# A change to a kernel

A Trainium2 kernel in raw Bass for eight cores. Each change is traced through the code before it is run; then its result is given, and at the end why.

## The inputs

The reference program's inputs, by name, type and shape, before any split over the cores:

~~~text
L0_attn_u: float32 [8, 1024, 512]
L0_attn_in_w: float32 [512, 1536]
L0_attn_in_b: float32 [1536]
L0_attn_short_w: float32 [1536, 3]
L0_attn_short_b: float32 [1536]
L0_attn_mlp_w1: float32 [3, 64]
L0_attn_mlp_b1: float32 [64]
L0_attn_mlp_w2: float32 [64, 64]
L0_attn_mlp_b2: float32 [64]
L0_attn_mlp_w3: float32 [64, 64]
L0_attn_mlp_b3: float32 [64]
L0_attn_mlp_wo: float32 [64, 512]
L0_attn_freq: float32 [1, 64]
L0_attn_filt_bias: float32 [512]
L0_attn_out_w: float32 [512, 512]
L0_attn_out_b: float32 [512]
L0_ffn_router_w: float32 [16, 512]
L0_ffn_router_b: float32 [16]
L0_ffn_w1: float32 [2048, 512]
L0_ffn_b1: float32 [2048]
L0_ffn_w2: float32 [512, 2048]
L0_ffn_b2: float32 [512]
~~~

## The kernel

This version passes the check below. Parts that the changes do not touch are left out, as marked.

~~~python
from contextlib import ExitStack
import numpy as np
import concourse.bass as bass
from concourse import mybir
F32 = mybir.dt.float32
F16 = mybir.dt.float16
ALU = mybir.AluOpType
ACT = mybir.ActivationFunctionType
AX_X = mybir.AxisListType.X
P = 128
NCORES, L, D = 8, 1024, 512
NI, FILT = 3 * D, 64
KD = D // P
NG = D // P
NJ = NI // P
NT = L // P
HF = 512
NCH, NTT = L // HF, HF // P
HID, NE, TOPK = 2048, 16, 4
EPS = 1e-5
NHALF, W = 2, D // 2
GH = NG // NHALF
NPOS = 8
NPAIR = NPOS // 2
FREQ = (0, 2, 4, 6, 1, 3, 5, 7)
# ... lines 26 to 32 stand in the diff
    with ctx:
        def sb(name, offset, shape, dt):
            return nc.alloc_sbuf_tensor_at(name, shape, dt, offset=offset)
        def sem(name):
            return ctx.enter_context(nc.semaphore(name))
        def wait(eng, s, n):
            if n > 0:
                eng.wait_ge(s, n)
        K = 1024
        XS = 384
        XT = XS + 16 * K
        INW = XT + 16 * K
        R56 = INW + 24 * K
        FM = R56 + 24 * K + 64
        IM = FM + 12800
        KH = IM + 12800
        X0 = KH + 34 * K
        KS = X0 + 16 * K
# ... lines 51 to 66 left out
        x0 = sb("x0", X0, [P, NG, L], F32)
# ... lines 68 to 81 left out
        t_m = sb("t_m", IM, [P, 10, W], F32)
        prod_even, prod_odd, prod_1 = ([sb(f"{n}_{k}", at + 4 * K * k, [P, 2, 2, W], F32) for k in range(2)]
                                       for n, at in (("prod_even", VX), ("prod_odd", VX + 8 * K), ("prod_1", X0 + 8 * K)))
        y32 = [sb(f"y32_{i}", KS + 4 * K * i, [P, 2, 2, W], F32) for i in range(2)]
        y_at = (R56, ZHL)
        yh = [sb(f"yh{h}", y_at[h], [P, NPOS, 2, W], F16) for h in range(NHALF)]
        yl = [sb(f"yl{h}", y_at[h] + 8 * K, [P, NPOS, 2, W], F16) for h in range(NHALF)]
        iv = [sb(f"iv{h}", (Z32, KS)[h], [P, NPOS, 2, GH, P], F32) for h in range(NHALF)]
        e_t = sb("e_t", XS, [P, 12, W], F32)
# ... lines 91 to 102 stand in the diff
        ht_lo = [sb(f"ht_lo{m}", X0 + 8 * K * m + 4 * K, [P, KD, HF], F16) for m in range(NCH)]
        NHB = 4
        hid_hi = [sb(f"hid_hi{i}", KS + 2 * K * i, [P, HF], F16) for i in range(NHB)]
        hid_lo = [sb(f"hid_lo{i}", KS + 2 * K * i + K, [P, HF], F16) for i in range(NHB)]
        xn2 = [sb(f"xn2_{i}", KS + 8 * K + 2 * K * i, [P, D], F32) for i in range(2)]
        relu = [sb(f"relu{i}", (KS + 12 * K, XS + 12 * K)[i], [P, HF], F32) for i in range(2)]
        rw_f = sb("rw_f", KS + 14 * K, [P, KD, NE], F32)
# ... lines 110 to 123 stand in the diff
        up_last = [sb(f"up_last{i}", XT + 4 * K * i, [P, L], F32) for i in range(2)]
        assert small <= 224 * K, small
        consts = tables["consts"]
        cuts = np.cumsum((0, P, NJ, 3 * NJ, NJ, 4))
        ident, in_b, short_w, short_b, mlp_v = (consts[:, i:j] for i, j in zip(cuts[:-1], cuts[1:]))
# ... lines 129 to 141 stand in the diff
        inw_in = [sem(f"inw_in{k}") for k in range(KD)]
        eps_d, pad0, tabs = sem("eps_d"), sem("pad0"), sem("tabs")
        st_d, ag_d, sd_d, rs_d, nm_d, xn_d, go = (sem(n) for n in ("st_d", "ag_d", "sd_d", "rs_d", "nm_d", "xn_d", "go"))
        xt_t, xt_h, xt_l = sem("xt_t"), sem("xt_h"), sem("xt_l")
        sw_set = sem("sw_set")
        inw_s, inw_h, inw_l = sem("inw_s"), sem("inw_h"), sem("inw_l")
        f_mm, f_dve, f_sin, k_mm, k_tap, k_fb = (sem(n) for n in ("f_mm", "f_dve", "f_sin", "k_mm", "k_tap", "k_fb"))
        up_mm, up_ev, cv_1, cv_2, vx_p, vx_t, xs_ev = (sem(n) for n in ("up_mm", "up_ev", "cv_1", "cv_2", "vx_p", "vx_t",
                                                                      "xs_ev"))
        bf_d, bf_p = sem("bf_d"), sem("bf_p")
# ... lines 152 to 171 stand in the diff
            return up[s] if s in (2, 3) else up[s % 2]
        def prod(i):
            return prod_1 if i == 1 else (prod_even, prod_odd)[i % 2]
        def up_bank(s):
            return 0 if s == NJ - 1 else 2 + 2 * (s % 2)
# ... lines 177 to 212 stand in the diff
        def tile_at(what, e):
            t, rest = divmod(e - PLAN[what], 2)
            return t if 0 <= t < NTT and not rest else None
        block = ctx.enter_context(nc.Block())
        @block.sync
        def _(sp):
            for t in range(NT):
                sp.dma_start(x_sb[:, t, :], a["x"][t * P:(t + 1) * P, :]).then_inc(x_in[t], 16)
            for k in range(KD):
                sp.dma_start(inw_f[:, k, :], a["in_w"][k * P:(k + 1) * P, :]).then_inc(inw_in[k], 16)
            sp.dma_start(decay[:, :, :], a["decay"].rearrange("(j p) c -> p j c", p=P)).then_inc(decay_in, 16)
            sp.dma_start(fwd_hi[:, :, :], a["fwd_hi"]).then_inc(fwd_in, 16)
# ... lines 225 to 257 stand in the diff
                sp.wait_ge(o_d, (m * NE + NE - 1) * NTT + t + 1)
                sp.dma_start(out[n * P:(n + 1) * P, :], xres[:, n, :]).then_inc(o_st, 16)
            sp.wait_ge(o_st, 16 * NT)
        @block.tensor
        def _(pe):
            mm = nc.tensor.matmul
            def mm3(o, s, m, start, stop):
                mm(o, s[0], m[0], start=start, stop=False)
                mm(o, s[0], m[1], start=False, stop=False)
                return mm(o, s[1], m[0], start=False, stop=stop)
            def filter_layer(n):
                if n:
                    pe.wait_ge(f_sin, n)
                for c in range(2):
                    cs = slice(FILT * c, FILT * (c + 1))
                    if n == 0:
                        last = mm(bank(6)[cs, :], fw1[:, :], zt[:, c * HF:(c + 1) * HF], start=True, stop=True)
                    else:
                        last = mm(bank(6)[cs, :], (fw2, fw3)[n - 1][cs, :], f_h[cs, :], start=True, stop=True)
                last.then_inc(f_mm, 1)
            def transpose_x(t):
# ... lines 279 to 284 left out
                for k in range(KD):
                    last = nc.tensor.transpose(bank(X_BANK[t])[:, k * P:(k + 1) * P], xn[t % 4][:, k * P:(k + 1) * P],
                                               ident[:, :])
                last.then_inc(xt_t, 1)
            def project_part(s, k, halves=range(2)):
                j, b = ORDER[s], up_bank(s)
                js = slice(j * P, (j + 1) * P)
                for c in halves:
                    cs = slice(c * HF, (c + 1) * HF)
                    last = mm3(bank(b + c), (inw_hi[:, k, js], inw_lo[:, k, js]), (xt_hi[:, k, cs], xt_lo[:, k, cs]),
# ... lines 295 to 310 left out
            def transpose_vx(h, r):
# ... lines 312 to 316 left out
                for j in range(4):
                    for g in range(GH):
                        at = pair_bank(r) * HF + j * W + g * P
                        last = nc.tensor.transpose(ps[:, at:at + P],
                                                   vx[:, GH * h + g, (4 * r + j) * P:(4 * r + j + 1) * P], ident[:, :])
                last.then_inc(vx_t, 1)
            def forward(n):
# ... lines 324 to 326 left out
                if n < 2 * NPAIR + 2:
                    wait(pe, k_ev, n - 1)
                else:
                    pe.wait_ge(pt_d, n - 2 * NPAIR - 1)
# ... lines 331 to 340 left out
                for i in range(2):
                    pos = 2 * p + i
                    for ri in range(2):
                        o = bank(pair_bank(n) + i)[:, ri * W:(ri + 1) * W]
                        for src in range(2):
                            at = ((0, 1), (2, 3))[ri][src] if pos == 0 else 1 + 3 * pos + ((0, 1), (1, 2))[ri][src]
                            last = mm3(o, (fwd_hi[:, at, :], fwd_lo[:, at, :]),
                                       (z_hi[:, pos, src, :], z_lo[:, pos, src, :]), src == 0, src == 1)
                last.then_inc(fw_mm, 1)
            def inverse(i):
                h, c, gi = i // 4, i // 2 % 2, i % 2
                pe.wait_ge(y_l, NPAIR * h + 2 * c + 2)
                pe.wait_ge(y_h, NPAIR * h + 2 * c + 2)
                wait(pe, iv_ev, i - 1)
                if i == 0:
                    pe.wait_ge(up_ev, NJ - 1)
                b = 2 + 2 * (i % 2)
                cs = slice(gi * P, (gi + 1) * P)
                for k in range(4):
# ... lines 360 to 366 stand in the diff
                last.then_inc(iv_mm, 1)
            pe.wait_ge(filt_in, 16 * 3)
            filter_layer(0)
# ... lines 370 to 414 left out
            for n in range(3 * NPAIR + 2, 4 * NPAIR):
                forward(n)
            pe.wait_ge(inv_in, 32)
            inverse(0)
            for i in range(1, 5):
                inverse(i)
# ... lines 421 to 435 stand in the diff
                n = m * NTT + t
                pe.wait_ge(xn_2, n + 1)
                if b == B_XT:
                    wait(pe, ht_h, n)
                    wait(pe, ht_l, n)
                    pe.wait_ge(x1_d, NT)
                else:
                    pe.wait_ge(x1_d, t + 1)
                for k in range(KD):
                    last = nc.tensor.transpose(bank(b)[:, k * P:(k + 1) * P], xn2[t % 2][:, k * P:(k + 1) * P],
                                               ident[:, :])
                last.then_inc(ht_t, 1)
            def route(m):
                pe.wait_ge(ht_h, (m + 1) * NTT)
                pe.wait_ge(ht_l, (m + 1) * NTT)
                for t in range(NTT):
                    ts = slice(t * P, (t + 1) * P)
                    for k in range(KD):
                        last = mm3(bank(B_RO[m])[:, t * NE:(t + 1) * NE], (ht_hi[m][:, k, ts], ht_lo[m][:, k, ts]),
                                   (rw_hi[:, k, :], rw_lo[:, k, :]), k == 0, k == KD - 1)
                last.then_inc(ro_mm, 1)
            def mlp_in(n, first=0, end=NTT):
                m, e = divmod(n, NE)
# ... lines 459 to 465 stand in the diff
                    pe.wait_ge(ht_h, m * NTT + end)
                    pe.wait_ge(ht_l, m * NTT + end)
                for k in range(KD):
                    last = mm3(bank(B_HID[n % 3])[:, ts], (w1_hi[:, k, es], w1_lo[:, k, es]),
                               (ht_hi[m][:, k, ts], ht_lo[m][:, k, ts]), k == 0, k == KD - 1)
                if end == NTT:
                    last.then_inc(f1, 1)
            def mlp_out(n):
                e = n % NE
# ... lines 475 to 481 stand in the diff
                i = n % NHB
                for t in range(NTT):
                    ts = slice(t * P, (t + 1) * P)
                    wait(pe, o_d, (n - 1) * NTT + t + 1 if n else 0)
                    mm3(bank(B_ACC + t), (hid_hi[i][:, ts], hid_lo[i][:, ts]), (w2_hi[:, e, :], w2_lo[:, e, :]),
                        True, True).then_inc(f2, 1)
            pe.wait_ge(iv_ev, 2 * NG)
            pe.wait_ge(up_ev, NJ)
# ... lines 490 to 514 stand in the diff
            out_chunk(1, range(NG - 1, NG))
            mlp_in(0, 0, 2)
            for t in range(2, NTT):
# ... lines 518 to 536 left out
        def _(act):
            fn = nc.scalar.activation
# ... lines 539 to 542 left out
            def norm_x(t):
                act.wait_ge(nm_d, t // 4 + 1)
                wait(act, xt_t, t - 3)
                fn(xn[t % 4][:, :], x_sb[:, t, :], ACT.Identity, bias=tables["shift"][:, t:t + 1],
                   scale=tables["rstd"][:, t:t + 1]).then_inc(xn_d, 1)
# ... lines 548 to 557 left out
            def evacuate(s):
                j = ORDER[s]
                src = bank(up_bank(s), 2)
                act.wait_ge(up_mm, s + 1)
                if s < NJ - 1:
                    if s >= 4:
                        act.wait_ge(cv_2, s - 3 if s < 6 else s - 1)
                    fn(up_of(s)[:, :], src, ACT.Identity, bias=in_b[:, j:j + 1], scale=1.0 / SW)
                else:
                    act.wait_ge(up_mm, NJ)
                    for k in range(2):
                        fn(up_last[k][:, :], src, ACT.Identity, bias=tap_bias[k][:, j:j + 1],
                           scale=tap_scale[k][:, j:j + 1])
                g = j % NG
                if j < NG:
                    act.wait_ge(k_tap, NT)
                    if g == NG // 2:
                        act.wait_ge(py_d, 2)
                    acc = x0[:, g, :]
                else:
                    wait(act, vx_p, g - 1)
                    acc = (acc_x1, acc_v)[j // NG - 1][g % 2][:, :]
                fn(acc, src, ACT.Identity, bias=t1_bias[:, j:j + 1], scale=t1_scale[:, j:j + 1]).then_inc(up_ev, 1)
# ... lines 581 to 586 left out
            def split_z(tr, odd):
                act.wait_ge(bf_d, ND * tr + (ND - 3 if odd else ND))
                wait(act, fw_mm, NPAIR * (tr - 1) + 2 + 2 * odd if tr else 0)
                ps_ = slice(4 * odd, 4 * odd + 4)
                fn(z_hi[:, ps_, :, :], z32[:, ps_, :, :], ACT.Copy).then_inc((z_he, z_ho)[odd], 1)
            def take_k(n):
                h, p = divmod(n, NPAIR)
                act.wait_ge(fw_mm, n + 1)
                if n == NPAIR - 1:
                    act.wait_ge(cv_2, 4)
# ... lines 597 to 599 left out
            def split_y(i):
                h, p = divmod(i, NPAIR)
                act.wait_ge(py_d, i + 1)
                if i == 0:
                    act.wait_ge(vx_p, NG)
                if h:
                    act.wait_ge(fw_mm, 3 * NPAIR + p + 1)
                fn(yh[h][:, 2 * p:2 * p + 2, :, :], y32[i % 2][:, :, :, :], ACT.Copy).then_inc(y_h, 1)
            def take_iv(i):
                h, c, gi = i // 4, i // 2 % 2, i % 2
                act.wait_ge(iv_mm, i + 1)
                if h == 0:
                    act.wait_ge(z_le, 4)
                    act.wait_ge(z_lo_, 4)
                else:
# ... lines 615 to 627 stand in the diff
                act.wait_ge(w_in[at], 16 * turn)
                fn(staged(i), staged(i), ACT.Copy, scale=SW).then_inc(w_s, 1)
                act.wait_ge(w_s, i + 1)
                fn(piece_parts(i)[0], staged(i), ACT.Copy).then_inc(w_h, 1)
# ... lines 632 to 635 left out
            act.dma_start(b1[:, :], a["b1"]).then_inc(b1_in, 16)
# ... lines 637 to 657 left out
            act.wait_ge(inw_l, KD)
# ... lines 659 to 690 left out
            evacuate(10)
            split_y(4)
            take_iv(0)
            split_y(5)
            take_iv(1)
            split_y(6)
            take_iv(2)
# ... lines 698 to 715 stand in the diff
                    .then_inc(ht_h, 1)
            def hidden(n):
                act.wait_ge(f1, n + 1)
                wait(act, h_l, n - 1)
                fn(relu[n % 2][:, :], bank(B_HID[n % 3]), ACT.Relu, bias=b1[:, n % NE:n % NE + 1]).then_inc(h_r, 1)
                act.wait_ge(h_r, n + 1)
                wait(act, f2, (n - NHB + 1) * NTT)
                fn(hid_hi[n % NHB][:, :], relu[n % 2][:, :], ACT.Copy).then_inc(h_h, 1)
            act.wait_ge(sm_in, 16 * 3)
            fn(rw_hi[:, :, :], rw_f[:, :, :], ACT.Copy, scale=SW).then_inc(rw_h, 1)
# ... lines 726 to 750 left out
        def _(dve):
            v = nc.vector
            tt, stt = v.tensor_tensor, v.scalar_tensor_tensor
# ... lines 754 to 818 left out
            def butterfly(tr, between=None):
                at = ND * tr
# ... lines 821 to 825 left out
                ends = t_m[:, 6:10, :].rearrange("p (r s) w -> p s r w", r=2)
                at_2, at_6 = FREQ.index(2), FREQ.index(6)
                f73 = slice(FREQ.index(7), FREQ.index(1), -2)
                def done(inst):
                    inst.then_inc(bf_d, 1)
# ... lines 831 to 853 left out
                A, B = t_ab[:, 0:4, :], t_ab[:, 4:8, :]
# ... lines 855 to 869 left out
            def multiply(i):
# ... lines 871 to 882 left out
                for k in range(2):
                    spec = spec_k[:, 2 * p:2 * p + 2, k:k + 1, hs].to_broadcast([P, 2, 2, W])
                    last = tt(prod(i)[k][:, :, :, :], x, spec, ALU.mult)
                    last.then_inc(pt_1, 1)
                dve.wait_ge(pt_1, 2 * i + 2)
                if p == 0:
                    last = tt(prod(i)[0][0:1, 0, 1, :], x[0:1, 0, 1, :], nyq_k[0:1, hs], ALU.mult)
# ... lines 890 to 910 left out
            for j in range(NT):
# ... lines 912 to 928 left out
                if j == 5:
                    dve.wait_ge(tabs, 4)
                    taps_w = short_w.rearrange("p (j k) -> p k j", k=3)
                    for k, shift in enumerate((1, 0)):
                        v.tensor_scalar(tap_scale[k][:, :], taps_w[:, shift, :], 1.0 / SW, None, ALU.mult).then_inc(tabs, 1)
# ... lines 934 to 944 left out
            v.tensor_scalar(b1[:, :], b1[:, :], SW, None, ALU.mult).then_inc(b1_s, 1)
# ... lines 946 to 967 left out
            split_y(5)
            short_conv(10)
            split_y(6)
# ... lines 971 to 1051 stand in the diff
            def norm_h(m, t):
                n = m * NTT + t
                wait(dve, ht_t, n - 1)
                v.tensor_scalar(xn2[t % 2][:, :], xres[:, n, :], mv2[:, 2 * n:2 * n + 1], rs2_t[:, n:n + 1],
                                ALU.subtract, ALU.mult).then_inc(xn_2, 1)
# ... lines 1057 to 1061 left out
            def top4(m):
                def by_tile(x):
                    return x[:, :].rearrange("p (t e) -> p t e", t=NTT)
                at = 6 * m
                dve.wait_ge(ro_mm, m + 1)
                stt(lg[:, :], bank(B_RO[m])[:, 0:NTT * NE], 1.0 / SW, rb[:, :], ALU.mult, ALU.add).then_inc(ro_ev, 1)
                dve.wait_ge(ro_ev, m + 1)
                dve.sem_inc(go, 1)
                for t in range(NTT):
                    last = v.max(top8[:, 8 * t:8 * t + 8], lg[:, t * NE:(t + 1) * NE])
                last.then_inc(tk, 1)
                dve.wait_ge(tk, at + 1)
                fourth = top8[:, :].rearrange("p (t e) -> p t e", t=NTT)[:, :, TOPK - 1:TOPK].to_broadcast([P, NTT, NE])
                tt(by_tile(above), by_tile(lg), fourth, ALU.is_gt)
                tt(by_tile(equal), by_tile(lg), fourth, ALU.is_equal).then_inc(tk, 1)
                dve.wait_ge(tk, at + 2)
                v.tensor_reduce(n_above[:, :], by_tile(above), AX_X, ALU.add)
                v.tensor_tensor_scan(rank[:, :], restart[:, :], equal[:, :], 0.0, ALU.mult, ALU.add).then_inc(tk, 1)
                dve.wait_ge(tk, at + 3)
                tt(by_tile(rank), by_tile(rank), n_above[:, :].unsqueeze(2).to_broadcast([P, NTT, NE]), ALU.add) \
                    .then_inc(tk, 1)
                dve.wait_ge(tk, at + 4)
                stt(rank[:, :], rank[:, :], float(TOPK), equal[:, :], ALU.is_le, ALU.mult).then_inc(tk, 1)
                dve.wait_ge(tk, at + 5)
                tt(above[:, :], rank[:, :], above[:, :], ALU.add).then_inc(tk, 1)
                dve.wait_ge(tk, at + 6)
                v.tensor_scalar(pick[m][:, :], above[:, :], 1.0 / (SW * SW), None, ALU.mult).then_inc(pk_d, 1)
# ... lines 1089 to 1091 left out
            def add_block(n):
# ... lines 1093 to 1095 left out
                for t in range(NTT):
                    x1 = xres[:, m * NTT + t, :]
# ... lines 1098 to 1103 left out
            first, second = slice(0, 2), slice(2, NTT)
# ... lines 1105 to 1154 left out
        def _(pool):
            g_ = nc.gpsimd
            tt, stt = g_.tensor_tensor, g_.scalar_tensor_tensor
# ... lines 1158 to 1162 left out
            def butterfly(tr):
                at = NP_ * tr
                x = (ks, ks, xs, xs)[tr][:, tr % 2, :, :]
                A, B = t_ab[:, 0:4, :], t_ab[:, 4:8, :]
                def done(inst):
                    inst.then_inc(bf_p, 1)
# ... lines 1169 to 1174 left out
                wait(pool, bf_d, ND * tr)
                done(tt(A, x[:, 0:4, :], x[:, 4:8, :], ALU.add))
                done(tt(B, x[:, 0:4, :], x[:, 4:8, :], ALU.subtract))
                pool.wait_ge(bf_p, at + 1)
                wait(pool, z_le, tr)
                done(tt(t_c[:, :, :], A[:, 0:2, :], A[:, 2:4, :], ALU.add))
                done(tt(z32[:, FREQ.index(4), :, :], A[:, 0:2, :], A[:, 2:4, :], ALU.subtract))
                pool.wait_ge(bf_p, at + 4)
# ... lines 1183 to 1186 left out
            def last_conv():
                acc = x0[:, NG - 1, :]
                pool.wait_ge(up_ev, NJ)
                tt(acc[:, 1:], acc[:, 1:], up_last[0][:, 0:L - 1], ALU.add).then_inc(cv_1, 1)
                pool.wait_ge(cv_1, NJ)
                tt(acc[:, 2:], acc[:, 2:], up_last[1][:, 0:L - 2], ALU.add).then_inc(cv_2, 1)
            def split_z(tr):
                pool.wait_ge(z_ho, tr + 1)
                wait(pool, fw_mm, NPAIR * tr if tr else 0)
                tt(z_lo[:, 4:8, :, :], z32[:, 4:8, :, :], z_hi[:, 4:8, :, :], ALU.subtract).then_inc(z_lo_, 1)
            def combine(i):
                kr, ki = prod(i)
                pool.wait_ge(pt_d, i + 1)
                if i == 0:
                    pool.wait_ge(bf_d, 3 * ND)
                wait(pool, y_l, i - 1)
# ... lines 1203 to 1237 stand in the diff
                tt(inw_f[:, k, :], inw_f[:, k, :], sw[:, :].to_broadcast([P, NI]), ALU.mult).then_inc(inw_s, 1)
            def split_inw(k):
                pool.wait_ge(inw_h, k + 1)
                tt(inw_lo[:, k, :], inw_f[:, k, :], inw_hi[:, k, :], ALU.subtract).then_inc(inw_l, 1)
            for k in range(KD - 1):
# ... lines 1243 to 1257 left out
            butterfly(3)
            combine(0)
            combine(1)
# ... lines 1261 to 1282 stand in the diff
            split_w(EARLY_W)
            for n in range(NTT):
                add_b2(n)
            for i in range(EARLY_W + 1, READY_W):
                split_w(i)
            for e in range(NE):
                if READY_W + e < NW:
                    split_w(READY_W + e)
# ... lines 1291 to 1294 left out
def layouts(x):
    def cols(v, n):
        return v.reshape(n, P).T
    mlp_v = np.stack([x["L0_attn_mlp_b1"], x["L0_attn_mlp_b2"], x["L0_attn_mlp_b3"],
                      x["L0_attn_freq"].reshape(FILT)], axis=1)
    fw = np.concatenate([x["L0_attn_mlp_w2"], x["L0_attn_mlp_w3"], x["L0_attn_mlp_wo"]], axis=1)
    return {
        "zt_w1": np.concatenate([position_features(), x["L0_attn_mlp_w1"]], axis=1),
        "in_w": x["L0_attn_in_w"],
        "filt_b": x["L0_attn_filt_bias"].reshape(1, D),
        "consts": np.concatenate([np.eye(P, dtype=np.float32), cols(x["L0_attn_in_b"], NJ),
                                  x["L0_attn_short_w"].reshape(NJ, P, 3).transpose(1, 0, 2).reshape(P, 3 * NJ),
# ... lines 1307 to 1313 stand in the diff
        "b1": cols(x["L0_ffn_b1"], NE),
        "w2t": x["L0_ffn_w2"].T,
        "b2": x["L0_ffn_b2"],
# ... lines 1317 to 1320 left out
def transform_matrices():
    q = np.arange(P)
    fwd, inv = [], []
    p = np.arange(P // 2)
    a0 = 2 * np.pi * np.outer(q, 16 * p) / 2048
    a8 = 2 * np.pi * np.outer(q, 8 + 16 * p) / 2048
    none = np.zeros((P, P // 2))
    s0 = -np.sin(a0)
    s0[:, 0] = np.cos(np.pi * q)
    fwd += [np.hstack([np.cos(a0), none]), np.hstack([none, np.cos(a8)]), np.hstack([s0, none]),
            np.hstack([none, -np.sin(a8)])]
# ... lines 1332 to 1344 stand in the diff
    t = np.linspace(0.0, 1.0, L, dtype=f)
    w = (f(2.0 * np.pi) * np.linspace(0.0, L - 1.0, L, dtype=f) / f(L)).astype(f)
    angle = f(0.0001) * w
    return np.stack([t, np.cos(angle), -np.sin(angle)]).astype(f)
def constants():
    f = np.float32
    t = np.linspace(0.0, 1.0, L, dtype=f)
    deltas = np.linspace(np.log(0.01) / 1.5, np.log(0.01) / 0.3, D, dtype=f)
    decay = np.exp(-t[:, None] * np.abs(deltas)[None, :])
    fwd, inv = (parts(m) for m in transform_matrices())
# ... lines 1355 to 1372 left out
~~~

## The check

Each version is built for the chip and then run in the instruction-level simulator with its race detector on. The run must end, and the outputs must be finite and agree with the reference within bounds. A version can fail by a data race, a semaphore race, a deadlock, NaN or inf, wrong values, a read of memory that it has not written, or a refusal by the build. The simulator fills memory that was never written with NaN and refuses most reads of bytes that still belong to an earlier tile. The race detector takes semaphore waits and drains, with what follows from them, as order. Queue order serves between TensorE's matmuls and transposes, except in the row-tile case below; on another engine it does not order a compute instruction's write after an earlier compute instruction's read, whatever the distance. It also counts as data races, when nothing orders them, two engines on one PSUM bank and 32-partition quadrant, reads included; two matmuls from different row tiles of one tiling mode into one bank and quadrant; and two Pool instructions in which different Q7 cores both read or both write the same 16 partitions, the cores being counted from each operand's start partition. A wait on an engine's compute instruction covers its earlier compute instructions. Most reads of SBUF or PSUM bytes last written under another tensor's name are refused, padding included.

## Change 1, to the kernel above

~~~diff
--- before.py
+++ after.py
@@ -26,7 +26,7 @@
 NMAT = 4 + 3 * (NPOS - 1)
 C1, C2, C3 = (float(np.cos(np.pi * k / 8)) for k in (1, 2, 3))
 TAN = C3 / C1
-SW, SK, SV, SY = 64.0, 64.0, 64.0, 64.0
+SW, SK, SV = 64.0, 64.0, 64.0
 ORDER = (8, 4, 9, 5, 10, 6, 11, 7, 0, 1, 2, 3)
 def build(nc, a, out):
     ctx = ExitStack()
@@ -91,12 +91,11 @@
         o_t = sb("o_t", VX, [P, 16, W], F32)
         yconv = sb("yconv", R56 + 8 * K, [P, NT, GH, P], F32)
         g_at = (FM, XT)
-        g_hi = [sb(f"g_hi{h}", g_at[h], [P, GH, L], F16) for h in range(NHALF)]
-        g_lo = [sb(f"g_lo{h}", g_at[h] + 4 * K, [P, GH, L], F16) for h in range(NHALF)]
+        gated = [sb(f"gated{h}", g_at[h], [P, GH, L], F32) for h in range(NHALF)]
         wst = [sb(f"wst{i}", at, [P, 1024], F32) for i, at in enumerate(
-            (XT + 8 * K, XT + 12 * K, FM + 8 * K, IM + 4 * K, KH + 8 * K, KH + 12 * K))]
+            (XT + 8 * K, XT + 12 * K, FM + 8 * K, IM + 4 * K))]
         w1_hi, w1_lo = (sb(n, INW + 16 * K * i, [P, KD, HID], F16) for i, n in enumerate(("w1_hi", "w1_lo")))
-        ow_hi, ow_lo = (sb(n, R56 + 16 * K + 4 * K * i, [P, KD, D], F16) for i, n in enumerate(("ow_hi", "ow_lo")))
+        ow = sb("ow", R56 + 16 * K, [P, KD, D], F32)
         w2_hi, w2_lo = (sb(n, KH + 16 * K * i, [P, NE, D], F16) for i, n in enumerate(("w2_hi", "w2_lo")))
         xres = sb("xres", ZHL, [P, NT, D], F32)
         ht_hi = [sb(f"ht_hi{m}", X0 + 8 * K * m, [P, KD, HF], F16) for m in range(NCH)]
@@ -110,14 +109,15 @@
         rw_hi, rw_lo = (sb(n, KS + 14 * K + 256 + 128 * i, [P, KD, NE], F16) for i, n in enumerate(("rw_hi", "rw_lo")))
         rb = sb("rb", KS + 14 * K + 512, [P, NTT * NE], F32)
         restart = sb("restart", KS + 14 * K + 768, [P, NTT * NE], F32)
-        out_b, b2 = (sb(n, IM + 2 * K * i, [P, D], F32) for i, n in enumerate(("out_b", "b2")))
+        b2 = sb("b2", IM + 2 * K, [P, D], F32)
+        out_b = sb("out_b", IM, [1, D], F32)
         small = END
         tables = {}
         for name, n in (("consts", P + 5 * NJ + 4), ("t1_scale", NJ), ("t1_bias", NJ), ("tap_scale0", NJ),
                         ("tap_bias0", NJ), ("tap_scale1", NJ), ("tap_bias1", NJ), ("stats", NT * 6), ("meanvar", NT * 2), ("std", NT), ("rstd", NT), ("shift", NT),
                         ("newton", NT), ("stats2", NT * 6), ("meanvar2", NT * 2), ("std2", NT), ("rstd2", NT),
                         ("newton2", NT), ("eps", 1), ("sw", 1), ("lg", 64), ("top8", 32), ("above", 64),
-                        ("equal", 64), ("n_above", 4), ("rank", 64), ("pick0", 64), ("pick1", 64), ("b1", NE)):
+                        ("equal", 64), ("n_above", 4), ("rank", 64), ("pick0", 64), ("pick1", 64), ("b1", NE), ("ones", P)):
             tables[name] = sb(name, small, [P, n], F32)
             small += -(-4 * n // 32) * 32
         up = [sb(f"up{i}", (R56 + 16 * K, KH + 24 * K)[i // 2] + 4 * K * (i % 2), [P, L], F32) for i in range(4)]
@@ -129,13 +129,13 @@
         (t1_scale, t1_bias, eps, lg, top8, above, equal, n_above, rank,
          b1) = (tables[n] for n in ("t1_scale", "t1_bias", "eps", "lg", "top8", "above", "equal", "n_above", "rank", "b1"))
         sw = tables["sw"]
+        ones = tables["ones"][0:1, :]
         pick = [tables[f"pick{m}"] for m in range(NCH)]
         tap_scale, tap_bias = ([tables[f"tap_{n}{k}"] for k in range(2)] for n in ("scale", "bias"))
         ps = ctx.enter_context(nc.psum_tensor("ps", [P, 8 * HF], F32))
         def bank(i, n=1):
             return ps[:, i * HF:(i + n) * HF]
-        OW_N, NST = 2, 4
-        NW = OW_N + NE
+        NST, NW = 4, NE
         x_in = [sem(f"x_in{t}") for t in range(NT)]
         const_in, filt_in, decay_in, fwd_in, inv_in = (sem(n) for n in ("const_in", "filt_in", "decay_in", "fwd_in",
                                                                       "inv_in"))
@@ -152,20 +152,20 @@
         z_he, z_ho, z_le, z_lo_ = (sem(n) for n in ("z_he", "z_ho", "z_le", "z_lo_"))
         fw_mm, k_ev, kn_d = sem("fw_mm"), sem("k_ev"), sem("kn_d")
         pt_1, pt_d, py_d, y_h, y_l = (sem(n) for n in ("pt_1", "pt_d", "py_d", "y_h", "y_l"))
-        iv_mm, iv_ev, ib_d, ib_p = (sem(n) for n in ("iv_mm", "iv_ev", "ib_d", "ib_p"))
-        g_d, g_h, g_l = sem("g_d"), sem("g_h"), sem("g_l")
-        w_in = [sem(f"w_in{i}") for i in range(NST + OW_N)]
+        iv_mm, iv_ev, ib_d = (sem(n) for n in ("iv_mm", "iv_ev", "ib_d"))
+        g_d = sem("g_d")
+        w_in = [sem(f"w_in{i}") for i in range(NST)]
+        ow_in, one_set = sem("ow_in"), sem("one_set")
         w_h, w_l = sem("w_h"), sem("w_l")
         b1_in, b1_s, sm_in, rw_h, rw_l, w_s = (sem(n) for n in ("b1_in", "b1_s", "sm_in", "rw_h", "rw_l", "w_s"))
         xr_in = [sem(f"xr_in{t}") for t in range(NT)]
-        ob_in, xr_b, xr_b2 = sem("ob_in"), sem("xr_b"), sem("xr_b2")
+        ob_in, b2_in, xr_b2 = sem("ob_in"), sem("b2_in"), sem("xr_b2")
         op_mm, x1_d, st2, ag2, sd2, rs2, xn_2 = (sem(n) for n in ("op_mm", "x1_d", "st2", "ag2", "sd2", "rs2", "xn_2"))
         ht_t, ht_h, ht_l = sem("ht_t"), sem("ht_h"), sem("ht_l")
         ro_mm, ro_ev, tk, pk_d = (sem(n) for n in ("ro_mm", "ro_ev", "tk", "pk_d"))
         f1, f2, h_r, h_h, h_l, o_d, o_st = (sem(n) for n in ("f1", "f2", "h_r", "h_h", "h_l", "o_d", "o_st"))
         ND, NP_ = 13, 8
-        NDI, NPI = 21, 9
-        ODD_SUMS = (0, 2, 4, 6, 8, 12)
+        NDI = 21
         X_BANK = (0, 1, 2, 3, 0, 1, 7, 6)
         TAP_BANK = X_BANK[4:]
         def up_of(s):
@@ -177,36 +177,29 @@
         def pair_bank(n):
             return (0, 6)[n % 2]
         def piece_parts(i):
-            if i < OW_N:
-                return [w[:, 2 * i:2 * i + 2, :] for w in (ow_hi, ow_lo)]
-            e, second = divmod(i - OW_N, 2)
+            e, second = divmod(i, 2)
             if second:
                 return [w[:, 2 * e:2 * e + 2, :] for w in (w2_hi, w2_lo)]
             return [w[:, :, 2 * e * P:(2 * e + 2) * P] for w in (w1_hi, w1_lo)]
         def piece_source(i):
-            if i < OW_N:
-                return a["out_w"][2 * i * P:(2 * i + 2) * P, :].rearrange("(k p) n -> p k n", p=P)
-            e, second = divmod(i - OW_N, 2)
+            e, second = divmod(i, 2)
             if second:
                 return a["w2t"][2 * e * P:(2 * e + 2) * P, :].rearrange("(e p) n -> p e n", p=P)
             return a["w1t"][:, 2 * e * P:(2 * e + 2) * P].rearrange("(k p) n -> p k n", p=P)
         def place(i):
-            return (NST + i, 1) if i < OW_N else ((i - OW_N) % NST, (i - OW_N) // NST + 1)
+            return i % NST, i // NST + 1
         def staged(i):
-            k = KD if i >= OW_N and (i - OW_N) % 2 == 0 else 2
-            return wst[place(i)[0]][:, :].rearrange("p (k n) -> p k n", k=k)
+            return wst[place(i)[0]][:, :].rearrange("p (k n) -> p k n", k=2 if i % 2 else KD)
         def wait_piece_room(eng, i):
             if i == 0:
-                eng.wait_ge(cv_2, NJ - 1)
-            if i == OW_N:
                 eng.wait_ge(up_mm, NJ)
                 eng.wait_ge(iv_mm, 2 * GH)
-            if i == OW_N + 1:
+            if i == 1:
                 eng.wait_ge(pt_d, NHALF * NPAIR)
         PLAN = dict(norm=2, transpose=3)
         ROUTE_AT, TOP_AT = 11, 11
         NB, AHEAD = NCH * NE, 2
-        EARLY_W = OW_N + 3
+        EARLY_W = 3
         READY_W = EARLY_W + 2
         B_RO, B_XT, B_HID, B_ACC = (7, 2), 2, (0, 1, 3), 4
         OP_BANK, FIRST_XT = (0, 1, 6, 7, 4, 5, 2, 3), (0, 1, 6, 7)
@@ -225,33 +218,32 @@
             sp.dma_start(fwd_lo[:, :, :], a["fwd_lo"]).then_inc(fwd_in, 16)
             def load_piece(i):
                 if i == 0:
-                    sp.wait_ge(pt_d, NPAIR + 2)
-                if i == OW_N:
                     sp.wait_ge(up_mm, NJ)
-                if i == OW_N + 2:
+                if i == 2:
                     sp.wait_ge(fw_mm, 4 * NPAIR)
-                if i == OW_N + 3:
+                if i == 3:
                     sp.wait_ge(iv_mm, 2 * NG)
-                if i >= OW_N + NST:
+                if i >= NST:
                     sp.wait_ge(w_l, i - NST + 1)
                 sp.dma_start(staged(i), piece_source(i)).then_inc(w_in[place(i)[0]], 16)
             sp.wait_ge(bf_d, 4 * ND)
             sp.dma_start(inv_hi[:, :, :], a["inv_hi"]).then_inc(inv_in, 16)
             sp.dma_start(inv_lo[:, :, :], a["inv_lo"]).then_inc(inv_in, 16)
-            for i in range(OW_N + 3):
+            sp.wait_ge(cv_2, NJ - 1)
+            sp.dma_start(ow[:, :, :], a["out_w"].rearrange("(k p) n -> p k n", p=P)).then_inc(ow_in, 16)
+            for i in range(3):
                 load_piece(i)
             sp.wait_ge(iv_mm, 2 * NG)
+            sp.dma_start(out_b[:, :], a["out_b"]).then_inc(ob_in, 16)
             for t in range(NT):
                 sp.dma_start(xres[:, t, :], a["x"][t * P:(t + 1) * P, :]).then_inc(xr_in[t], 16)
-            for dst, name in ((out_b, "out_b"), (b2, "b2")):
-                sp.dma_start(dst[:, :], a[name].partition_broadcast(P)).then_inc(ob_in, 16)
-            load_piece(OW_N + 3)
+            sp.dma_start(b2[:, :], a["b2"].partition_broadcast(P)).then_inc(b2_in, 16)
+            load_piece(3)
             sp.wait_ge(ib_d, 2 * NDI)
-            sp.wait_ge(ib_p, 2 * NPI)
             sp.dma_start(rw_f[:, :, :], a["rwt"].rearrange("(k p) n -> p k n", p=P)).then_inc(sm_in, 16)
             sp.dma_start(rb[:, :], a["rb"].partition_broadcast(P)).then_inc(sm_in, 16)
             sp.dma_start(restart[:, :], a["restart"].partition_broadcast(P)).then_inc(sm_in, 16)
-            for i in range(OW_N + NST, NW):
+            for i in range(NST, NW):
                 load_piece(i)
             for n in range(NT):
                 m, t = divmod(n, NTT)
@@ -360,7 +352,7 @@
                     pos = 4 * c + k
                     o = ps[:, b * HF + k * 2 * P:b * HF + (k + 1) * 2 * P]
                     for src in range(2):
-                        at = 2 * src if pos == 0 else 1 + 3 * pos + 1 - src
+                        at = 2 * src if pos == 0 else 1 + 3 * pos + src
                         last = mm3(o, (yh[h][:, pos, src, cs], yl[h][:, pos, src, cs]),
                                    [v[:, at:at + 2, :].rearrange("p a n -> p (a n)") for v in (inv_hi, inv_lo)],
                                    src == 0, src == 1)
@@ -421,15 +413,11 @@
             project(NJ - 1)
             for i in range(5, 8):
                 inverse(i)
-            def out_high(n, g):
+            def out_bias(n):
+                mm(bank(OP_BANK[n]), ones, out_b[:, :], start=True, stop=False)
+            def out_part(n, g):
                 h, gi = divmod(g, GH)
-                high = g_hi[h][:, gi, n * P:(n + 1) * P]
-                mm(bank(OP_BANK[n]), high, ow_hi[:, g, :], start=g == 0, stop=False)
-                mm(bank(OP_BANK[n]), high, ow_lo[:, g, :], start=False, stop=False)
-            def out_low(n, g):
-                h, gi = divmod(g, GH)
-                last = mm(bank(OP_BANK[n]), g_lo[h][:, gi, n * P:(n + 1) * P], ow_hi[:, g, :],
-                          start=False, stop=g == NG - 1)
+                last = mm(bank(OP_BANK[n]), gated[h][:, gi, n * P:(n + 1) * P], ow[:, g, :], start=False, stop=g == NG - 1)
                 if g == NG - 1:
                     last.then_inc(op_mm, 1)
             def transpose_h(m, t, b):
@@ -459,7 +447,7 @@
                 es, ts = slice(e * P, (e + 1) * P), slice(first * P, end * P)
                 wait(pe, h_r, n - 2)
                 if m == 0 and e % 2 == 0:
-                    pe.wait_ge(w_l, OW_N + e + 1)
+                    pe.wait_ge(w_l, e + 1)
                     if e == 2:
                         pe.wait_ge(x1_d, NT)
                 if n in (0, NE):
@@ -475,7 +463,7 @@
                 pe.wait_ge(h_h, n + 1)
                 pe.wait_ge(h_l, n + 1)
                 if n < NE and e % 2 == 0:
-                    pe.wait_ge(w_l, OW_N + e + 2)
+                    pe.wait_ge(w_l, e + 2)
                 if n == 0:
                     pe.wait_ge(x1_d, NT)
                     pe.wait_ge(ro_ev, 1)
@@ -490,25 +478,25 @@
             pe.wait_ge(pt_d, 2 * NPAIR)
             def out_chunk(m, groups):
                 for g in groups:
-                    pe.wait_ge(w_l, g // GH + 1)
-                    pe.wait_ge(g_h, g + 1)
-                    pe.wait_ge(g_l, g + 1)
+                    pe.wait_ge(g_d, g + 1)
                     for n in range(m * NTT, (m + 1) * NTT):
-                        out_high(n, g)
-                        out_low(n, g)
+                        out_part(n, g)
+            pe.wait_ge(ob_in, 16)
+            pe.wait_ge(one_set, 1)
+            pe.wait_ge(ow_in, 16)
+            for n in range(NTT):
+                out_bias(n)
             out_chunk(0, range(GH))
-            pe.wait_ge(ib_d, 2 * NDI - 8)
+            pe.wait_ge(ib_d, NDI + 8)
+            for n in range(NTT, NT):
+                out_bias(n)
             out_chunk(1, range(GH))
-            pe.wait_ge(w_l, OW_N)
-            pe.wait_ge(g_h, NG - 1)
             for n in range(NTT):
-                out_high(n, NG - 2)
-            pe.wait_ge(g_h, NG)
-            pe.wait_ge(g_l, NG)
+                pe.wait_ge(g_d, NG - 1)
+                out_part(n, NG - 2)
             for n in range(NTT):
-                out_low(n, NG - 2)
-                out_high(n, NG - 1)
-                out_low(n, NG - 1)
+                pe.wait_ge(g_d, NG)
+                out_part(n, NG - 1)
             out_chunk(1, range(GH, NG - 1))
             for t in range(2):
                 transpose_h(0, t, FIRST_XT[t])
@@ -615,13 +603,6 @@
                     act.wait_ge(y_l, 2 * NPAIR)
                 fn(iv[h][:, 4 * c:4 * c + 4, :, gi, :], bank(2 + 2 * (i % 2), 2).rearrange("p (f k q) -> p f k q", f=4, k=2),
                    ACT.Copy).then_inc(iv_ev, 1)
-            def split_g(g):
-                h, gi = divmod(g, GH)
-                act.wait_ge(g_d, g + 1)
-                act.wait_ge(fw_mm, 4 * NPAIR)
-                if h:
-                    act.wait_ge(cv_2, NJ)
-                fn(g_hi[h][:, gi, :].rearrange("p (j q) -> p j q", j=NT), yconv[:, :, gi, :], ACT.Copy).then_inc(g_h, 1)
             def split_w(i):
                 wait_piece_room(act, i)
                 at, turn = place(i)
@@ -698,18 +679,11 @@
             take_iv(3)
             split_y(7)
             take_iv(4)
-            for i in range(OW_N):
+            evacuate(11)
+            for i in range(5, 8):
+                take_iv(i)
+            for i in range(EARLY_W):
                 split_w(i)
-            evacuate(11)
-            for i in range(5, 7):
-                take_iv(i)
-            split_g(0)
-            take_iv(7)
-            split_g(1)
-            for i in range(OW_N, EARLY_W):
-                split_w(i)
-            split_g(2)
-            split_g(3)
             def split_h(m, t, b):
                 act.wait_ge(ht_t, m * NTT + t + 1)
                 fn(ht_hi[m][:, :, t * P:(t + 1) * P], bank(b).rearrange("p (k t) -> p k t", k=KD), ACT.Copy) \
@@ -971,81 +945,75 @@
             def gate(g):
                 h, gi = divmod(g, GH)
                 dve.wait_ge(ib_d, NDI * (h + 1))
-                dve.wait_ge(cv_2, NJ - NG + g + 1)
-                y = yconv[:, :, gi, :]
-                stt(y, y, SY / L, x0[:, g, :].rearrange("p (j q) -> p j q", j=NT), ALU.mult, ALU.mult).then_inc(g_d, 1)
-            def split_g(g):
-                h, gi = divmod(g, GH)
-                dve.wait_ge(g_h, g + 1)
-                g_parts = [v[h][:, gi, :].rearrange("p (j q) -> p j q", j=NT) for v in (g_lo, g_hi)]
-                tt(g_parts[0], yconv[:, :, gi, :], g_parts[1], ALU.subtract) \
-                    .then_inc(g_l, 1)
+                dve.wait_ge(cv_2, NJ if h else NJ - NG + g + 1)
+                if g == 0:
+                    dve.wait_ge(fw_mm, 4 * NPAIR)
+                stt(gated[h][:, gi, :].rearrange("p (j q) -> p j q", j=NT), yconv[:, :, gi, :], 1.0 / L,
+                    x0[:, g, :].rearrange("p (j q) -> p j q", j=NT), ALU.mult, ALU.mult).then_inc(g_d, 1)
             def inverse_butterfly(h):
-                at, base = NDI * h, NPI * h
-                x = iv[h][:, :, :, :, :].rearrange("p f k g q -> p f k (g q)")
-                def z(f, ri):
-                    return x[:, FREQ.index(f), ri, :]
+                at = NDI * h
+                x = iv[h][:, :, :, :, :].rearrange("p f k g q -> p (f k) (g q)")
                 def y(j):
                     return yconv[:, j, :, :].rearrange("p j g q -> p j (g q)")
-                def e(n):
-                    return e_t[:, n, :]
-                def o(n):
-                    return o_t[:, n, :]
                 def done(inst):
                     inst.then_inc(ib_d, 1)
-                C_, D_, PV, UQ, W1_, W3_, E0 = 0, 1, 2, 4, 6, 7, 8
-                S17, D17, S35, D35, A, B = ODD_SUMS
-                d17s35, d35s17 = slice(D17, S35 + 2, 3), slice(D35, S17, -5)
+                def after(n):
+                    dve.wait_ge(ib_d, at + n)
+                s2, d2, s2v_d2u, d2v_up = (e_t[:, s, :] for s in (slice(0, 2), slice(2, 4), slice(1, 3), slice(5, 2, -2)))
+                base, near, far, mid = e_t[:, 4:6, :], e_t[:, 6:8, :], e_t[:, 8:10, :], e_t[:, 10:12, :]
+                both = e_t[:, 6:10, :]
+                s_odd, d_odd, turns, ab = (o_t[:, s, :] for s in (slice(0, 4), slice(4, 8), slice(8, 12), slice(0, 4)))
+                u17v17, u35v35, d35_s17, d17_s35 = (o_t[:, s, :] for s in (
+                    slice(0, 6, 5), slice(2, 8, 5), slice(6, 0, -5), slice(4, 2, -1)))
+                sums, diffs, across, ends = (o_t[:, s, :] for s in (
+                    slice(12, 14), slice(14, 16), slice(13, 15), slice(12, 16, 3)))
+                f2, f6 = x[:, 2:4, :], x[:, 6:8, :]
+                f13 = x[:, 8:12, :].rearrange("p (f k) w -> p f (k w)", k=2)
+                f75 = x[:, 12:16, :].rearrange("p (f k) w -> p f (k w)", k=2)[:, ::-1, :]
                 dve.wait_ge(iv_ev, 4 * (h + 1))
                 if h == 0:
                     dve.wait_ge(bf_p, 4 * NP_)
-                done(tt(e(C_), z(0, 0), z(0, 1), ALU.add))
-                done(tt(e(D_), z(0, 0), z(0, 1), ALU.subtract))
-                if h == 0:
+                    dve.wait_ge(py_d, 2 * NPAIR)
                     split_y(2 * NPAIR - 1)
-                else:
-                    split_g(GH * h - 1)
-                done(tt(e(slice(PV, PV + 2)), x[:, FREQ.index(2), :, :], x[:, FREQ.index(6), :, :], ALU.add))
-                done(tt(e(slice(UQ, UQ + 2)), x[:, FREQ.index(2), :, :], x[:, FREQ.index(6), :, :], ALU.subtract))
-                dve.wait_ge(ib_d, at + 4)
-                done(tt(e(slice(E0, E0 + 4, 3)), e(slice(C_, C_ + 2)), x[:, FREQ.index(4), :, :], ALU.add))
-                done(tt(e(slice(E0 + 1, E0 + 3)), e(slice(C_, C_ + 2)), x[:, FREQ.index(4), :, :], ALU.subtract))
-                done(tt(e(W1_), e(UQ), e(PV + 1), ALU.subtract))
-                done(tt(e(W3_), e(UQ), e(PV + 1), ALU.add))
-                dve.wait_ge(ib_p, base + 4)
-                done(stt(o(slice(A + 1, B + 1, 3)), o(d35s17), TAN, o(d17s35), ALU.mult, ALU.add))
-                done(stt(o(slice(A + 3, B + 3, 3)), o(d17s35), -TAN, o(d35s17), ALU.mult, ALU.add))
-                dve.wait_ge(ib_d, at + 8)
-                wait(dve, g_l, GH * h)
-                wait(dve, g_h, GH * h)
-                done(tt(y(slice(0, 7, 6)), e(slice(E0, E0 + 2)), e(slice(PV, UQ + 2, 3)), ALU.add))
-                done(tt(y(slice(4, 1, -2)), e(slice(E0, E0 + 2)), e(slice(PV, UQ + 2, 3)), ALU.subtract))
-                done(stt(y(slice(1, 8, 6)), e(slice(W1_, W1_ + 2)), C2, e(slice(E0 + 2, E0 + 4)), ALU.mult, ALU.add))
-                done(stt(y(slice(5, 2, -2)), e(slice(W1_, W1_ + 2)), -C2, e(slice(E0 + 2, E0 + 4)), ALU.mult, ALU.add))
-                dve.wait_ge(ib_d, at + 10)
-                dve.wait_ge(ib_p, base + NPI - 1)
-                done(tt(o(slice(3, 6)), o(slice(A + 1, A + 4)), o(slice(B, B + 3)), ALU.add))
-                dve.wait_ge(ib_d, at + 15)
-                dve.wait_ge(ib_p, base + NPI)
-                one = [slice(n, n + 1) for n in range(16)]
-                done(tt(y(one[0]), y(one[0]), o(one[A]), ALU.add))
-                done(tt(y(one[4]), y(one[4]), o(one[B + 3]), ALU.subtract))
-                for j, n, c in ((slice(1, 6, 4), slice(0, 3, 2), C1), (slice(3, 8, 4), slice(5, 2, -2), -C1),
-                                (one[2], one[1], C2), (one[6], one[4], -C2)):
-                    done(stt(y(j), o(n), c, y(j), ALU.mult, ALU.add))
+                done(tt(s2, f2, f6, ALU.add))
+                done(tt(d2, f2, f6, ALU.subtract))
+                done(tt(s_odd.rearrange("p (f k) w -> p f (k w)", k=2), f13, f75, ALU.add))
+                done(tt(d_odd.rearrange("p (f k) w -> p f (k w)", k=2), f13, f75, ALU.subtract))
+                done(tt(base[:, 0, :], x[:, 0, :], x[:, 4, :], ALU.add))
+                done(tt(base[:, 1, :], x[:, 0, :], x[:, 4, :], ALU.subtract))
+                after(2)
+                done(stt(near, s2v_d2u, C2, x[:, 5:0:-4, :], ALU.mult, ALU.add))
+                done(stt(far, s2v_d2u, -C2, x[:, 5:0:-4, :], ALU.mult, ALU.add))
+                after(6)
+                done(tt(sums, u17v17, u35v35, ALU.add))
+                done(tt(diffs, u17v17, u35v35, ALU.subtract))
+                done(stt(turns[:, 0:2, :], d35_s17, TAN, d17_s35, ALU.mult, ALU.add))
+                done(stt(turns[:, 2:4, :], d17_s35, -TAN, d35_s17, ALU.mult, ALU.add))
+                wait(dve, g_d, GH * h)
+                done(tt(y(slice(0, 1)), base[:, 0:1, :], s2[:, 0:1, :], ALU.add))
+                done(tt(y(slice(4, 5)), base[:, 0:1, :], s2[:, 0:1, :], ALU.subtract))
+                after(12)
+                done(stt(ab, turns, C1, both, ALU.mult, ALU.add))
+                done(stt(mid, across, C2, d2v_up, ALU.mult, ALU.add))
+                after(14)
+                done(tt(y(slice(0, 5, 4)), y(slice(0, 5, 4)), ends, ALU.add))
+                after(15)
+                done(tt(y(slice(1, 6, 4)), ab[:, 1:4:2, :], ab[:, 0:3:2, :], ALU.add))
+                done(tt(y(slice(7, 2, -4)), ab[:, 1:4:2, :], ab[:, 0:3:2, :], ALU.subtract))
+                after(16)
+                done(tt(y(slice(2, 3)), mid[:, 0:1, :], mid[:, 1:2, :], ALU.add))
+                done(tt(y(slice(6, 7)), mid[:, 0:1, :], mid[:, 1:2, :], ALU.subtract))
             for h in range(NHALF):
                 inverse_butterfly(h)
                 for g in range(GH * h, GH * h + GH):
                     gate(g)
-                for g in range(GH * h, GH * h + GH if h else GH - 1):
-                    split_g(g)
             st2_t, mv2, sd2_t, rs2_t, nw2 = (tables[n] for n in ("stats2", "meanvar2", "std2", "rstd2", "newton2"))
             def residual(m, t, b):
                 n = m * NTT + t
                 x1 = xres[:, n, :]
                 dve.wait_ge(op_mm, n + 1)
-                dve.wait_ge(xr_b, n + 1)
-                stt(x1, bank(b), 1.0 / (SY * SW), x1, ALU.mult, ALU.add).then_inc(x1_d, 1)
+                dve.wait_ge(xr_in[n], 16)
+                tt(x1, bank(b), x1, ALU.add).then_inc(x1_d, 1)
             def stats_h(n):
                 dve.wait_ge(x1_d, n + 1)
                 v.bn_stats(st2_t[:, 6 * n:6 * n + 6], xres[:, n, :]).then_inc(st2, 1)
@@ -1203,35 +1171,12 @@
                 y = y32[i % 2]
                 tt(y[:, :, 0, :], kr[:, :, 0, :], ki[:, :, 1, :], ALU.subtract)
                 tt(y[:, :, 1, :], kr[:, :, 1, :], ki[:, :, 0, :], ALU.add).then_inc(py_d, 1)
-            def odd_inverse(h):
-                at = NPI * h
-                x = iv[h][:, :, :, :, :].rearrange("p f k g q -> p f k (g q)")
-                S17, D17, S35, D35, A, B = ODD_SUMS
-                def o(n):
-                    return o_t[:, n, :]
-                def done(inst):
-                    inst.then_inc(ib_p, 1)
-                pool.wait_ge(iv_ev, 4 * (h + 1))
-                if h:
-                    pool.wait_ge(ib_d, NDI * h)
-                f1_, f3_, f5_, f7_ = (x[:, FREQ.index(f), :, :] for f in (1, 3, 5, 7))
-                done(tt(o_t[:, S17:S17 + 2, :], f1_, f7_, ALU.add))
-                done(tt(o_t[:, D17:D17 + 2, :], f1_, f7_, ALU.subtract))
-                done(tt(o_t[:, S35:S35 + 2, :], f3_, f5_, ALU.add))
-                done(tt(o_t[:, D35:D35 + 2, :], f3_, f5_, ALU.subtract))
-                pool.wait_ge(ib_p, at + 4)
-                done(tt(o(A), o(S17), o(S35), ALU.add))
-                done(tt(o(A + 2), o(S17), o(S35), ALU.subtract))
-                done(tt(o(B + 1), o(D17 + 1), o(D35 + 1), ALU.add))
-                done(tt(o(B + 3), o(D17 + 1), o(D35 + 1), ALU.subtract))
-                pool.wait_ge(ib_p, at + NPI - 1)
-                pool.wait_ge(ib_d, NDI * h + 10)
-                done(tt(o(slice(0, 3)), o(slice(A + 1, A + 4)), o(slice(B, B + 3)), ALU.subtract))
             def split_w(i):
                 pool.wait_ge(w_h, i + 1)
                 hi, lo = piece_parts(i)
                 tt(lo, staged(i), hi, ALU.subtract).then_inc(w_l, 1)
             g_.memset(sw[:, :], SW).then_inc(sw_set, 1)
+            g_.memset(ones, 1.0).then_inc(one_set, 1)
             pool.wait_ge(sw_set, 1)
             def scale_inw(k):
                 pool.wait_ge(inw_in[k], 16)
@@ -1261,22 +1206,10 @@
             split_z(3)
             for i in range(2, 2 * NPAIR):
                 combine(i)
-            odd_inverse(0)
-            split_w(0)
             last_conv()
-            odd_inverse(1)
-            for i in range(1, OW_N):
+            for i in range(EARLY_W):
                 split_w(i)
-            def add_out_b(n):
-                pool.wait_ge(xr_in[n], 16)
-                tt(xres[:, n, :], xres[:, n, :], out_b[:, :], ALU.add).then_inc(xr_b, 1)
-            pool.wait_ge(ob_in, 32)
-            for n in range(NTT):
-                add_out_b(n)
-            for i in range(OW_N, EARLY_W):
-                split_w(i)
-            for n in range(NTT, NT):
-                add_out_b(n)
+            pool.wait_ge(b2_in, 16)
             def add_b2(n):
                 pool.wait_ge(xn_2, n + 1)
                 tt(xres[:, n, :], xres[:, n, :], b2[:, :], ALU.add).then_inc(xr_b2, 1)
@@ -1307,7 +1240,7 @@
                                   cols(x["L0_attn_short_b"], NJ), np.concatenate([mlp_v, mlp_v])], axis=1),
         "fw": np.concatenate([fw, fw]),
         "out_w": x["L0_attn_out_w"],
-        "out_b": x["L0_attn_out_b"],
+        "out_b": x["L0_attn_out_b"].reshape(1, D),
         "rwt": x["L0_ffn_router_w"].T,
         "rb": np.concatenate([x["L0_ffn_router_b"]] * NTT),
         "w1t": x["L0_ffn_w1"].T,
@@ -1332,13 +1265,13 @@
     c0, n0 = np.cos(a0).T.copy(), -np.sin(a0).T
     c0[0] *= 0.5
     n0[0] = 0.5 * np.cos(np.pi * q)
-    none = none.T
-    inv += [np.vstack([c0, none]), np.vstack([none, np.cos(a8).T]), np.vstack([n0, none]), np.vstack([none, -np.sin(a8).T])]
+    c8, n8 = np.cos(a8).T, -np.sin(a8).T
+    inv += [np.vstack([c0, c8]), np.vstack([c0, -c8]), np.vstack([n0, n8]), np.vstack([n0, -n8])]
     for f in FREQ[1:]:
         ang = 2 * np.pi * np.outer(q, f + 16 * np.arange(P)) / 2048
         c, s = np.cos(ang), np.sin(ang)
         fwd += [c, -s, -c]
-        inv += [-s.T, c.T, s.T]
+        inv += [c.T, -s.T, -c.T]
     return [np.stack(m, axis=1) for m in (fwd, inv)]
 def position_features():
     f = np.float32
~~~

### Trace

1. Hunks in order.
- `SY` goes. `g_hi/g_lo` (F16) become `gated` (F32) at FM and XT. `wst` drops to four slots. `ow_hi/ow_lo` become F32 `ow` at R56+16K. `out_b` becomes [1, D], and a table `ones` of 512 bytes is added.
- `NST, NW = 4, NE`. Semaphores `ib_p, g_h, g_l, xr_b` go; `ow_in, one_set, b2_in` come. `NDI` stays 21.
- Piece numbering loses its `OW_N` offset. SP loads `ow` and `out_b`.
- PE `inverse` uses `1 + 3 * pos + src`. `out_bias/out_part` replace the hi/lo matmuls.
- ACT loses `split_g` and reorders `evacuate(11)`.
- DVE gets a new `gate`, a whole inverse butterfly and a new `residual`.
- Pool loses `odd_inverse` and `add_out_b`, and sets `ones`.
- Host code gives `out_b` one row and changes the inverse matrices.

2. Inverse matrices. For pos ≥ 1, entries from 1+3·pos are c, -s, -c. src 0 takes (c, -s) and src 1 takes (-s, -c), so k=0 gives u = yr·c - yi·s and k=1 gives v = -(yr·s + yi·c). A block j then adds u·cos(πfj/8) + v·sin(πfj/8). For pos 0, src 0 takes [c0;c8],[c0;-c8] and src 1 takes [n0;n8],[n0;-n8], so x0 = f0+f8 (even j) and x1 = f0-f8 (odd j). Each stack is 64+64 rows, and the count is 4+21 = 25 = NMAT.

3. Even frequencies. `FREQ` gives x[2:4] = f2, x[4:6] = f4, x[6:8] = f6. Slots e0..e3 are u2+u6, v2+v6, u2-u6, v2-v6. Base is (x0+u4, x0-u4). `x[:, 5:0:-4, :]` is (v4, x1), so near = (v4 + C2·e1, x1 + C2·e2), with the minus signs in far. Required at j=1: x1+v4+C2(e1+e2) = near0+near1. At j=3: far1-far0; at 5: far0+far1; at 7: near1-near0. These agree with the `ab` pairings once the odd part is added.

4. Odd frequencies. `f75` reversed is (f7, f5), so o0..o7 are s17u, s17v, s35u, s35v, d17u, d17v, d35u, d35v. `slice(0,6,5)` is (0,5), `slice(2,8,5)` is (2,7), `slice(6,0,-5)` is (6,1) and `slice(4,2,-1)` is (4,3).
- j=0 needs s17u+s35u = o12 and j=4 needs d17v-d35v = o15; `ends` is slots 12 and 15.
- j=2 needs C2(o13+o14) and j=6 needs C2(o13-o14). mid0 = base1+C2·o13 and mid1 = e3+C2·o14; their sum and difference match.
- j=1 needs C1·d17u+C3·d35u+C1·s35v+C3·s17v = C1(t0+t1); j=7 is C1(t1-t0); j=5 is C1(t2+t3); j=3 is C1(t3-t2). `y(slice(7,2,-4))` is j=7,3, taking ab1-ab0 and ab3-ab2.
The arithmetic is right in all eight blocks.

5. Do the `after(n)` counts cover same-engine hazards? Increments: 1-2 s2,d2; 3-4 odd; 5-6 base; 7-8 near, far; 9-10 sums, diffs; 11-12 turns; 13-14 y0,y4; 15 ab; 16 mid; 17 ends; 18-19; 20-21. Near needs 2. Sums need 4, and y0 needs 5; both have 6. `ab` overwrites o0..o3, whose last reader is number 12: `after(12)`. It also covers near/far and `across`. 17 has 14, 18-19 have 15, and 20-21 have 16. The total is 21 = `NDI`. For h=1, e_t and o_t are rewritten after `gate(0)` waited `ib_d` ≥ 21; yconv is rewritten after `wait(dve, g_d, GH * h)`, which is 2.

6. o_t lies on prod_even and prod_odd (VX to VX+16K), and DVE now writes all of it. Pool's combines read there, and `dve.wait_ge(py_d, 2 * NPAIR)` stands first. Can that wait stall? combine(7) needs y_l ≥ 6, from `split_y(5)` earlier on DVE, so no cycle. `split_y(7)` still supplies y_l 8 for inverse(6) and take_iv(4); ACT's own `split_y(7)` precedes take_iv(4).

7. `gated`. Each is 2·1024·4 = 8 KiB, the old hi+lo extent. FM: `dve.wait_ge(fw_mm, 4 * NPAIR)` at g=0 frees the forward matrices. XT: up_last is read by Pool, and h=1 waits cv_2 ≥ 12. wst slots start at XT+8K and FM+8K, clear of it.

8. Can SP's `sp.wait_ge(cv_2, NJ - 1)` reach 11 with Pool's increment while the eleventh DVE conv is unfinished? ACT formerly waited for this before evacuate(11). Pool's last_conv needs up_ev 12, from evacuate(11), which now follows take_iv(4). That take's branch waits `act.wait_ge(y_l, 2 * NPAIR)`, reached by DVE's `split_y(7)`, which comes after `short_conv(10)`. Pool's increment is therefore always twelfth. `ow` fills R56+16K..24K, the up0/up1 bytes, and yconv ends at R56+16K.

9. Pieces. place(i) = (i%4, i//4+1). Loads 0 and 1 have up_mm, 2 has fw_mm 16, 3 has iv_mm 8, and i ≥ 4 waits w_l i-3. Even pieces hold w1 for experts i and i+1, hence `w_l` e+1; odd ones hold w2, hence e+2. w1 over INW and R56..8K has up_mm 12 and iv_mm 4; w2 over KH has pt_d 8. EARLY_W = 3 on both ACT and Pool; ACT's later calls are left out.

10. Output matmuls. `ones` [1,128] and `out_b` [1,512] share one partition, and F32 pairs with F32. one_set, ob_in and ow_in are awaited. out_b is loaded after iv_mm 8, so the inverse matrices at IM are free. Bank clearance: 0,1 by up_ev 12; 6,7 by pt_d 8; 2-5 by iv_ev 8. Each bank holds one group: start in `out_bias`, stop at g=3. Is the one-row bias against 128-row matmuls a row-tile race? All bias matmuls sit on rows from 0, so no two row tiles of one mode meet in a bank, and the later matmuls use the full array. `ib_d` ≥ 29 needs only DVE's h=1 start, which PE has already fed.

11. Residual. gated carries 1/L and no SY or SW, so adding the bank directly is right. The tt has one PSUM input, and `xr_in[n]` replaces xr_b. Pool's add_b2 has b2_in 16 and xn_2. `rw_f` over iv1 waits ib_d 42; Pool no longer reads iv.

12. Space. END is left out, so the total cannot be formed. The tables grow by 512 bytes; rounded to 32, they now sum to 4224 bytes.

13. Forecast. No fault follows from the printed lines. The riskiest new access is DVE's write of o_t over the product buffers, closed by the py_d 8 wait. What remains are the unseen END margin and the K=1 F32 matmul. A pass is expected.

Verdict before the run: it passes the check (chance of passing: 82 in 100).

### Result

The version passed the check.

## Why change 1 passed

A near version failed with a data race:

~~~text
RaceCondition: Single-core race (core 0)
READ(e_t_95) without proper synchronization with prior op WRITE(e_t_95) which is DVE instruction #187, but this READ is only synchronized with DVE instructions through #186.
Prior Instruction I-3460 : DVE TensorTensor out=[dt.float32@e_t_95_set+1024:[[3072, 128], [1, 256]]] in=[dt.float32@iv0_93_set:[[4096, 128], [1, 256]], dt.float32@iv0_93_set+1024:[[4096, 128], [1, 256]]] op=AluOpType.add  update:S[ib_d]++1
Current Instruction I-3470 : DVE TensorTensor out=[dt.float32@yconv_97_set:[[2048, 128], [1, 256]]] in=[dt.float32@e_t_95_set+1024:[[3072, 128], [1, 256]], dt.float32@e_t_95_set:[[3072, 128], [1, 256]]] op=AluOpType.add  update:S[ib_d]++1
~~~

From that version to this one:

~~~diff
--- before.py
+++ after.py
@@ -946,5 +946,5 @@
                 h, gi = divmod(g, GH)
                 dve.wait_ge(ib_d, NDI * (h + 1))
-                dve.wait_ge(cv_2, NJ - NG + g + 1)
+                dve.wait_ge(cv_2, NJ if h else NJ - NG + g + 1)
                 if g == 0:
                     dve.wait_ge(fw_mm, 4 * NPAIR)
@@ -985,5 +985,5 @@
                 done(stt(near, s2v_d2u, C2, x[:, 5:0:-4, :], ALU.mult, ALU.add))
                 done(stt(far, s2v_d2u, -C2, x[:, 5:0:-4, :], ALU.mult, ALU.add))
-                after(4)
+                after(6)
                 done(tt(sums, u17v17, u35v35, ALU.add))
                 done(tt(diffs, u17v17, u35v35, ALU.subtract))
~~~

The tightest place is the ordering inside DVE's own new inverse butterfly. The check does not let a later DVE instruction read what an earlier one wrote on queue order alone; a semaphore wait or a drain must cover it. The check's statement and the message both give this rule.

Count the increments of `ib_d` in one half: two for `s2` and `d2`, two for `s_odd` and `d_odd`, then `base[:, 0, :]` as the fifth and `base[:, 1, :]` as the sixth. The add into `y(slice(0, 1))` is the thirteenth. It reads `base[:, 0:1, :]`. The last `ib_d` wait before it is `after(6)`, which covers both base writes; `after(12)` stands only later.

The near version had `after(4)` there. Its message names that pair: I-3460 writes `e_t_95_set+1024`, slot 4, from two pieces of `iv0`, and I-3470 reads it into `yconv`. DVE #187 is the fifth increment, and the read was synchronized only through #186, the fourth. The arithmetic lines are the same in both versions. The other line that differs, the `cv_2` wait in `gate`, has no part in this message. It closes a separate hazard: at g = 2 the near version waited only for 11, while Pool's `last_conv`, the twelfth, could still be reading `up_last` at XT, where `gated[1]` lies.

On a chip the near version was not run. The Trainium skill's VectorE page says DRAIN does not make a same-engine read after a write safe, but its measured cases are consecutive operations, and one intervening operation removed them. Here seven stand between.

The trace in hindsight. The forecast was right. Step 5 decided it: it counted the thirteenth increment as needing 5 and having 6, which is the dependence the near version broke. Step 13 named the `o_t` write as the riskiest access instead; the `py_d` wait does close it, but the near run failed elsewhere.



Step 12 left the space total open because END is not printed, and step 13 kept the one-row F32 matmul in doubt; the pass settles that both are accepted by the build and the simulator. Step 9 rested its split counts partly on left-out calls, as it said. Step 8 took `short_conv(10)` as the last of eleven DVE convolutions; the earlier calls are left out. Step 7's `cv_2` ≥ 12 is the other wait that the near version lacked.

To carry over. When a butterfly is regrouped on one engine, number every increment and check that each read, including one several instructions later, has a wait at least as high as the number of the write it uses.
